# A change to a kernel

A Trainium2 kernel in raw Bass. Each change is traced through the code before it is run; then its result is given, and at the end why.

## The inputs

From the reference program:

~~~python
kernel_name = 'mk_prb_d1_jaxref_r2_8f5741'
~~~

The reference program's inputs, by name, type and shape:

~~~text
L0_attn_x: float32 [2, 4096, 512]
L0_attn_qkv_weight: float32 [1536, 512]
L0_attn_proj_weight: float32 [512, 512]
L0_attn_proj_bias: float32 [512]
L0_ffn_enc_w: float32 [512, 1024]
L0_ffn_enc_b: float32 [1024]
L0_ffn_s2c_w: float32 [1024, 64]
L0_ffn_s2c_b: float32 [64]
L0_ffn_r_w1: float32 [64, 64]
L0_ffn_r_b1: float32 [64]
L0_ffn_r_w2: float32 [64, 8]
L0_ffn_r_b2: float32 [8]
L0_ffn_e_w1: float32 [8, 64, 512]
L0_ffn_e_b1: float32 [8, 512]
L0_ffn_e_w2: float32 [8, 512, 64]
L0_ffn_e_b2: float32 [8, 64]
L0_ffn_c2s_w: float32 [64, 1024]
L0_ffn_c2s_b: float32 [1024]
L0_ffn_dec_w: float32 [1024, 512]
L0_ffn_dec_b: float32 [512]
L0_ffn_ln_g: float32 [512]
L0_ffn_ln_b: float32 [512]
~~~

## The kernel

This version passes the check below. Parts that the changes do not touch are left out, as marked.

~~~python
from contextlib import ExitStack
import concourse.bass as bass
from concourse import mybir
ALU = mybir.AluOpType
ACT = mybir.ActivationFunctionType
AX = mybir.AxisListType
F32 = mybir.dt.float32
F32R = mybir.dt.float32r
P = 128
BATCH, SEQ, DIM = 2, 4096, 512
TOK = BATCH * SEQ
BLK = 512
NB = TOK // BLK
NT = BLK // P
KC = DIM // P
HID = 1024
HC = HID // P
MOE = 64
NE = 8
EH = 512
EC = EH // P
NJ = NE * EC
HEADS, HD = 32, 16
HG = P // HD
LN_EPS = 1e-5
DEN_EPS = 1e-15
DEC_ORDER = (2, 0, 1, 3)
COLUMNS = (("enc_b", HC), ("c2s_b", HC), ("e_b1", NJ), ("r_b1", 1), ("s2c_b", 1), ("r_b2", NE))
COLS = sum(n for _, n in COLUMNS)
SMALL = P + NE + P
def wait(eng, sem, value):
    if isinstance(value, int) and value <= 0:
        return
    eng.wait_ge(sem, value)
def f32(ap):
    return ap.bitcast(F32)
class Bench:
    def __init__(self, nc, ctx, tag):
        self.nc, self.ctx, self.tag = nc, ctx, tag
    def sb(self, name, shape, dt=F32):
        return self.ctx.enter_context(self.nc.sbuf_tensor(self.tag + name, shape, dt))
    def first_use(self, name, shape):
        with self.nc.sbuf_tensor(self.tag + name, shape, F32) as t:
            return t
    def psum(self, name):
        return self.ctx.enter_context(self.nc.psum_tensor(self.tag + name, [P, 512], F32))
    def sem(self, name):
        return self.ctx.enter_context(self.nc.semaphore(self.tag + name))
def pass3(pe, out, w_hi, w_lo, x_hi, x_lo, start, stop):
    pe.matmul(out, w_hi, x_hi, start=start, stop=False)
    pe.matmul(out, w_lo, x_hi, start=False, stop=False)
    return pe.matmul(out, w_hi, x_lo, start=False, stop=stop)
class Branch:
    def __init__(self, nc, b, d):
        self.out = b.sb("out", [P, NT, DIM])
        self.gain = b.sb("ln_g", [P, DIM])
        self.half_down = b.sb("half_down", [P, NT])
        self.st, self.mv = b.sb("st2", [P, NT, 6]), b.sb("mv2", [P, NT, 2])
        self.ve, self.rs = b.sb("ve2", [P, NT]), b.sb("rs2", [P, NT])
        self.eps4, self.held = b.sb("eps4", [P, NT]), b.sb("held", [P, NT])
        self.dram = d["ffn"]
        self.dec_out, self.fstat, self.fmv, self.fve, self.frs, self.fnorm, self.scaled, self.stored = (
            b.sem(n) for n in ("dec_out", "fstat", "fmv", "fve", "frs", "fnorm", "scaled", "out_stored"))
    def hold(self, dve, k, sem, value):
        dve.wait_ge(sem, value)
        dve.memset(self.held[:, k:k + 1], 0.0)
    def stats_dve(self, dve, blk, k):
        dve.wait_ge(self.dec_out, blk * NT + DEC_ORDER.index(k) + 1)
        dve.bn_stats(self.st[:, k, :], self.out[:, k, :]).then_inc(self.fstat, 1)
        if k == NT - 1:
            self.hold(dve, 1, self.fstat, blk * NT + NT)
            for t in range(NT):
                dve.bn_aggr(self.mv[:, t, :], self.st[:, t, :]).then_inc(self.fmv, 1)
    def stats_pool(self, pool, blk):
        pool.wait_ge(self.fmv, blk * NT + NT)
        wait(pool, self.fnorm, blk * NT)
        pool.tensor_tensor(self.ve[:, :], self.mv[:, :, 1], self.eps4[:, :], ALU.add).then_inc(self.fve, 1)
        pool.wait_ge(self.fve, blk + 1)
        pool.tensor_tensor(self.rs[:, :], self.ve[:, :], self.half_down[:, :], ALU.pow).then_inc(self.frs, 1)
    def norm_dve(self, dve, blk, k):
        dve.wait_ge(self.frs, blk + 1)
        dve.wait_ge(self.fmv, blk * NT + NT)
        dve.tensor_scalar(self.out[:, k, :], self.out[:, k, :], self.mv[:, k, 0:1], self.rs[:, k:k + 1],
                          ALU.subtract, ALU.mult).then_inc(self.fnorm, 1)
    def scale_pool(self, pool, blk, k):
        pool.wait_ge(self.fnorm, blk * NT + k + 1)
        pool.tensor_tensor(self.out[:, k, :], self.out[:, k, :], self.gain[:, :], ALU.mult).then_inc(self.scaled, 1)
    def store(self, sp, blk):
        sp.wait_ge(self.scaled, blk * NT + NT)
        sp.dma_start(self.dram[bass.ds(blk * NT, NT), :, :].rearrange("t p c -> p t c"), self.out[:, :, :])\
            .then_inc(self.stored, 16)
def ffn_weights(b, branch):
    w = {}
    w["e1_raw"] = b.first_use("e1_raw", [P, NE * EH])
# ... lines 95 to 129 left out
def load_x(sp, d, w, blk):
    sp.dma_start(w["x"][:, :, :], d["x"][bass.ds(blk * NT, NT), :, :].rearrange("t p c -> p t c"))\
        .then_inc(w["x_in"], 16)
# ... lines 133 to 143 left out
        def _(sp):
            load_x(sp, d, w, 0)
            sp.wait_ge(w["x_in"], 16)
            for c in range(KC):
                sp.dma_start(w["enc_raw"][:, c, :], d["enc_w"][:, c * HID:(c + 1) * HID]).then_inc(w["enc_in"][c], 16)
            sp.dma_start(w["s2c_raw"][:, :, :], d["s2c_w"][:, :].rearrange("p (c n) -> p c n", c=HC))\
                .then_inc(w["s2c_in"], 16)
        @block.gpsimd
        def _(pool):
            pool.dma_start(small[:, :], d["small"][:, :]).then_inc(small_in, 16)
            pool.dma_start(w["cols"][:, :], d["cols"][:, :]).then_inc(cols_in, 16)
            pool.dma_start(w["ln_g"][:, :], d["ln_g"][:, :]).then_inc(gain_in, 16)
            n = 0
            def diagonal(t, base):
                nonlocal n
                wait(pool, drawn, n)
                pool.affine_select(out=t, in_=t, compare_op=ALU.not_equal, fill=1.0, base=base,
                                   pattern=[[-1, t.shape[1]]], channel_multiplier=1).then_inc(drawn, 1)
                n += 1
            pool.wait_ge(consts, 3)
            diagonal(w["ident"][:, :], 0)
            for base in (0, MOE, -MOE):
                diagonal(twicef[:, :], base)
            for base in (0, -NE):
                diagonal(pickf[:, :], base)
            pool.wait_ge(gain_in, 16)
        @block.vector
        def _(dve):
            dve.memset(w["ident"][:, :], 0.0).then_inc(consts, 1)
            dve.memset(twicef[:, :], 0.0).then_inc(consts, 1)
            dve.memset(pickf[:, :], 0.0).then_inc(consts, 1)
            dve.memset(pbf[:, :], 0.0).then_inc(consts, 1)
            dve.memset(onesf[:, :], 1.0).then_inc(consts, 1)
            dve.memset(w["half_down"][:, :], -0.5).then_inc(consts, 1)
            dve.memset(w["probs"][:, :, :], -1.0).then_inc(consts, 1)
            dve.memset(w["top2"][:, :, :], -1.0).then_inc(consts, 1)
            dve.memset(w["comb_pad"][:, :, :], 0.0).then_inc(consts, 1)
            dve.wait_ge(consts, 9)
            for r in (64, 96):
                dve.memset(pbf[r:r + 1, :], 1.0).then_inc(consts, 1)
            dve.wait_ge(consts, 11)
            dve.tensor_copy(w["pick_bias"][:, :], pbf[:, :]).then_inc(const_copied, 1)
            dve.tensor_copy(w["ones"][:, :], onesf[:, :]).then_inc(const_copied, 1)
            dve.wait_ge(small_in, 16)
            dve.tensor_copy(w["r1"][:, :], r_w1).then_inc(const_copied, 1)
            dve.tensor_copy(w["r2"][:, :], r_w2).then_inc(const_copied, 1)
            dve.tensor_copy(w["b2h"][:, :], e_b2).then_inc(const_copied, 1)
            dve.wait_ge(const_copied, 5)
            dve.tensor_tensor(w["r1"][MOE:P, :], r_w1[MOE:P, :], f32(w["r1"][MOE:P, :]),
                              ALU.subtract).then_inc(const_copied, 1)
            dve.tensor_tensor(w["r2"][MOE:P, :], r_w2[MOE:P, :], f32(w["r2"][MOE:P, :]),
                              ALU.subtract).then_inc(const_copied, 1)
            dve.tensor_tensor(w["b2l"][:, :], e_b2, f32(w["b2h"][:, :]), ALU.subtract).then_inc(const_copied, 1)
            dve.wait_ge(cols_in, 16)
            dve.tensor_scalar(w["enc_b"], w["enc_b"], 0.5, None, ALU.mult).then_inc(const_copied, 1)
            dve.tensor_scalar(w["c2s_b"], w["c2s_b"], 0.5, None, ALU.mult).then_inc(const_copied, 1)
            dve.wait_ge(drawn, 6)
            dve.tensor_copy(w["twice"][:, :], twicef[:, :]).then_inc(const_copied, 1)
            dve.tensor_copy(w["pick"][:, :], pickf[:, :]).then_inc(const_copied, 1)
            dve.wait_ge(const_copied, 12)
AHEAD = ("enc_part", "enc", "s2c", "cont")
TWO_AHEAD = ("load_x", "ln_stats", "ln_norm", "turn", "xt", "xsplit")
BEHIND = ("dec_end", "fin_stats", "fin_norm")
LAG = 4
def ffn_steps():
    at = {}
    def put(j, *steps):
        at.setdefault(j, []).extend(steps)
# ... lines 212 to 252 left out
SPLITS = ([("enc", c) for c in range(KC)] + [("s2c", 0)] + [("e1", q) for q in range(4)] + [("e2", q) for q in range(2)]
          + [("c2s", 0)] + [("dec", q) for q in range(4)])
def ffn_prologue_steps():
    def norm(i):
        return [("ln_stats", t, i) for t in range(NT)] + [("ln_norm", t, i) for t in range(NT)]
    def turns(i, *between):
        steps = []
        for c in range(KC):
            steps += [("turn", c, i), ("xt", c, i)] + [(*b, i) for b in between[c:c + 1]] + [("xsplit", c, i)]
        return steps
    def splits(*names):
        return [("split_w", n, -1) for n, (name, _) in enumerate(SPLITS) if name in names]
# ... lines 265 to 274 left out
def run_ffn(nc, d, w, branch, ahead):
    with ExitStack() as ctx:
# ... lines 277 to 340 left out
        def rounded(n):
            s = slice(n % 2 * 2, n % 2 * 2 + 2)
            return hidh[MOE:P, s, :].rearrange("p a b -> p (a b)")
# ... lines 344 to 380 left out
        def first(i):
            return isinstance(i, int) and i < 0
        def enc_bank(m, i):
            return bD[2 + m % 2] if first(i) else bD[2]
        DEC = HC - 1 + NT
        @block.sync
        def _(sp):
            def load(name, q, source):
                sp.dma_start(split_of(name, q)[0], source).then_inc(w_in[(name, q)], 16)
            def columns(name, q, n):
                return d[name][:, q * n:(q + 1) * n]
            def store_xt(blk, c):
                sp.wait_ge(xt_out, blk * KC + c + 1)
                sp.dma_start(d["xt"][:, bass.ds(blk * KC * BLK + c * BLK, BLK)],
                             xt[:, c % 2, :]).then_inc(xt_stored[c % 2], 16)
            def step(name, k, i, e):
                if name == "load_x":
                    sp.wait_ge(turned, (i + 2) * KC)
                    load_x(sp, d, w, i + 2)
                if name == "load_rest":
                    for q in range(2):
                        load("e2", q, columns("e_w2", q, 1024).rearrange("p (j n) -> p j n", n=MOE))
                    load("c2s", 0, d["c2s_w"][:, :])
                    sp.dma_start(comb_b[:, 0, :], d["dec_b"][:, :]).then_inc(dec_b_in, 16)
                    for q in range(4):
                        load("dec", q, columns("dec_w", q, 1024).rearrange("p (c n) -> p c n", n=DIM))
                if name == "xt":
                    store_xt(i + 2, k)
                if name == "fin_norm" and k == NT - 1:
                    branch.store(sp, i - 1)
                if name == "e1" and k == NJ - 1 and isinstance(i, int) and i == NB - 1:
                    sp.wait_ge(enc_done, NB * HC)
                    for h in range(2):
                        sp.wait_ge(xt_stored[h], 16 * NB * KC // 2)
                    sp.dma_start(ahead["xt"][:, 0:KC * BLK], d["xt"][:, 0:KC * BLK]).then_inc(ahead["xt_in"][0], 16)
                    sp.wait_ge(e1_done, NB * NJ)
                    for h in range(2):
                        sp.dma_start(ahead["wkv"][h], d["wkv"][h]).then_inc(ahead["wkv_in"][h], 16)
                    sp.dma_start(ahead["xt"][:, KC * BLK:2 * KC * BLK], d["xt"][:, KC * BLK:2 * KC * BLK])\
                        .then_inc(ahead["xt_in"][1], 16)
            for q in range(4):
                load("e1", q, columns("e_w1", q, 1024))
            walk(sp, step)
            for s in xt_stored:
                sp.wait_ge(s, 16 * NB * KC // 2)
        @block.tensor
        def _(pe):
            def take_e(e):
                bank, had = e
                if had is not None:
                    name, k, i = had
                    if name == "turn":
                        pe.wait_ge(xt_out, (i + 2) * KC + k + 1)
                    else:
                        pe.wait_ge(hid_out, i * NJ + k + 1)
                return bE[bank]
            def step(name, k, i, e):
# ... lines 438 to 444 left out
                elif name == "enc_part":
# ... lines 446 to 452 left out
                    if c == 0:
                        wait(pe, sp_out, blk * HC + m - (1 if first(i) else 0))
                        if m == 0:
                            wait(pe, dec_out, (i - 1) * NT + 1)
# ... lines 457 to 502 left out
                elif name == "spread":
                    pe.wait_ge(combrow_out, i + 1)
                    if k == 0:
                        wait(pe, dec_out, i * NT)
                    else:
                        pe.wait_ge(combb_out, i * NE + k)
                    pe.matmul(bD[3][:, :], w["pick"][:, k:k + 1].broadcast_to([2 * NE, P]), w["rows"][0:2 * NE, :],
# ... lines 510 to 515 left out
                elif name == "e2":
                    expert, q = divmod(k, EC)
                    pe.wait_ge(hidl_out, i * NJ + k + 1)
                    if q == 0 and expert < 2:
                        wait(pe, dec_out, (i - 1) * NT + expert + 2)
                    elif q == 0 and expert > 2:
                        pe.wait_ge(z_out, i * NE + expert - 2)
                    elif q == 0:
# ... lines 524 to 541 left out
                elif name == "dec_bias":
                    if k == 0:
                        if isinstance(i, int) and i == 0:
                            pe.wait_ge(biased, 4)
                        pe.wait_ge(z_out, i * NE + NE)
                    elif k == 2 and not (isinstance(i, int) and i == NB - 1):
                        pe.wait_ge(sp_out, (i + 2) * HC)
                    elif k == 3:
# ... lines 550 to 565 left out
        def _(act):
            def step(name, k, i, e):
                if name == "split_w":
                    act.wait_ge(w_in[SPLITS[k]], 16)
                    raw, hi, *lo = split_of(*SPLITS[k])
                    if lo:
                        act.activation(hi, raw, ACT.Copy).then_inc(wh_out, 1)
                    else:
                        wait(act, wl_out, k - 1)
                        act.activation(rounded(k), raw[MOE:P, :], ACT.Copy)
# ... lines 576 to 578 left out
                elif name == "xt":
                    blk = i + 2
                    n = blk * KC + k
                    act.wait_ge(turned, n + 1)
                    if not (isinstance(n, int) and n < 2):
                        act.wait_ge(xl_out, n - 1)
                        act.wait_ge(xt_stored[k % 2], (blk * KC // 2 + k // 2) * 16)
# ... lines 586 to 603 left out
                elif name == "rt1":
                    act.wait_ge(rt1_done, i + 1)
                    act.wait_ge(contl_out, i + 1)
                    act.activation(cont[:, :], bG[:, :], ACT.Relu, bias=w["r_b1"]).then_inc(rh_out, 1)
                elif name == "route" and k == 0:
                    act.wait_ge(route, i * 16 + 3)
                    act.activation(ex[:, :, :], lgm[:, :, :], ACT.Exp).then_inc(exp_out, 1)
                elif name == "comb_t":
                    act.wait_ge(combt_done, i + 1)
                    if isinstance(i, int) and i == 0:
                        act.wait_ge(biased, 4)
                    wait(act, dup_done, i)
# ... lines 616 to 621 left out
                elif name == "e1":
                    n = i * NJ + k
                    act.wait_ge(e1_done, n + 1)
                    if k >= 2:
                        act.wait_ge(hidl_out, n - 1)
                    else:
                        wait(act, ratel_out, (i - 1) * HC + HC - 1 + k)
                    act.activation(hid[:, k % 2, :], bE[e[0]][:, :], ACT.Relu,
                                   bias=w["e_b1"][:, k:k + 1]).then_inc(hid_out, 1)
                    if k % 2:
                        act.wait_ge(hid_out, n + 1)
                        if k >= 4:
                            act.wait_ge(e2_done, n - 3)
                        else:
                            wait(act, dec_done, i * DEC)
                        act.activation(hidh[:, k % 4, :], hid[:, k % 2, :], ACT.Copy).then_inc(hidh_act, 1)
# ... lines 638 to 640 left out
                elif name == "c2s":
                    n = i * HC + k
                    act.wait_ge(c2s_done, n + 1)
                    if k >= 2:
                        act.wait_ge(ratel_out, n - 1)
                    else:
                        act.wait_ge(hidl_out, i * NJ + NJ - 1 + k)
                        if k % 2:
# ... lines 649 to 660 left out
        def _(dve):
            def hold(k, sem, value):
                branch.hold(dve, k, sem, value)
            def split(src, hi, lo, hi_sem, lo_sem, n):
                dve.tensor_copy(hi, src).then_inc(hi_sem, 1)
                dve.wait_ge(hi_sem, n)
                dve.tensor_tensor(lo, src, f32(hi), ALU.subtract).then_inc(lo_sem, 1)
            def step(name, k, i, e):
                if name == "split_w":
                    dve.wait_ge(wh_out, k + 1)
                    raw, hi, *lo = split_of(*SPLITS[k])
                    if lo:
                        dve.tensor_tensor(lo[0], raw, f32(hi), ALU.subtract).then_inc(wl_out, 1)
                    else:
                        dve.tensor_tensor(hi[MOE:P, :], raw[MOE:P, :], f32(rounded(k)), ALU.subtract)\
                            .then_inc(wl_out, 1)
# ... lines 677 to 728 left out
                    def over(q):
                        return s4[:, q, :].unsqueeze(2).broadcast_to(wide)
                    def after(n, ins):
                        ins.then_inc(route, 1)
                        dve.wait_ge(route, r + n)
# ... lines 734 to 767 left out
                elif name == "e1":
                    n = i * NJ + k
                    if k >= 4:
                        dve.wait_ge(e2_done, n - 3)
                    else:
                        wait(dve, dec_done, i * DEC)
                    if k % 2:
                        dve.wait_ge(hidh_act, i * (NJ // 2) + k // 2 + 1)
                    else:
                        dve.wait_ge(hid_out, n + 1)
                        dve.tensor_copy(hidh[:, k % 4, :], hid[:, k % 2, :]).then_inc(hidh_dve, 1)
# ... lines 779 to 781 left out
                elif name == "z":
# ... lines 783 to 785 left out
                    if e == 0:
                        wait(dve, accl_out, i)
                        target = acc[:, :]
                    else:
                        wait(dve, acc_out, i * (NE - 2) + max(e - 2, 0))
                        target = z[:, e % 2, :]
# ... lines 792 to 802 left out
                elif name == "c2s":
                    n = i * HC + k
                    dve.wait_ge(rate_out, n + 1)
                    if k >= 4:
                        dve.wait_ge(dec_done, i * DEC + k - 3)
                    else:
                        dve.wait_ge(e2_done, i * NJ + NJ)
                    split(hid[:, k % 2, :], hidh[:, k % 4, :], hidl[:, k % 4, :], rateh_out, ratel_out, n + 1)
                elif name == "fin_stats":
                    branch.stats_dve(dve, i - 1, k)
                elif name == "fin_norm":
                    branch.norm_dve(dve, i - 1, k)
            walk(dve, step)
        @block.gpsimd
        def _(pool):
            def step(name, k, i, e):
                if name == "ln_stats" and k == NT - 1:
                    blk = i + 2
                    pool.wait_ge(xmv, blk * NT + NT)
                    wait(pool, xnorm, blk * NT)
                    pool.tensor_tensor(ve[:, :], mv[:, :, 1], eps[:, :], ALU.add).then_inc(xve, 1)
                    pool.wait_ge(xve, blk + 1)
                    pool.tensor_tensor(rs[:, :], ve[:, :], w["half_down"][:, :], ALU.pow).then_inc(xrs, 1)
                elif name == "fin_stats" and k == NT - 1:
                    branch.stats_pool(pool, i - 1)
                elif name == "fin_norm":
                    branch.scale_pool(pool, i - 1, k)
                elif name == "z" and 0 < k < NE - 1:
                    e = k
                    pool.wait_ge(z_out, i * NE + e + 1)
                    wait(pool, acc_out, i * (NE - 2) + e - 1)
                    pool.tensor_tensor(acc[:, :], acc[:, :], z[:, e % 2, :], ALU.add).then_inc(acc_out, 1)
            pool.memset(eps[:, :], LN_EPS).then_inc(xeps, 1)
            pool.memset(eps4[:, :], 4 * LN_EPS).then_inc(xeps, 1)
            pool.wait_ge(xeps, 2)
            walk(pool, step)
VW = 2 * P + 2
# ... lines 840 to 843 left out
    def then(ins):
        nonlocal done
        done += 1
        ins.then_inc(kv["closed"], 1)
        dve.wait_ge(kv["closed"], done)
    then(dve.tensor_tensor(num[:, :, :], total[:, :, 0:P], total[:, :, P:2 * P], ALU.add))
    then(dve.tensor_tensor(numm[:, :, :], num[:, :, :],
                           mask[:, :, :].rearrange("p a b -> p (a b)").unsqueeze(1).broadcast_to([P, KC, P]),
                           ALU.mult))
    then(dve.tensor_copy(numh[:, :, :], numm[:, :, :]))
    then(dve.tensor_tensor(numl[:, :, :], numm[:, :, :], f32(numh[:, :, :]), ALU.subtract))
    then(dve.tensor_tensor(den[:, :, :], mask[:, :, 0:1].rearrange("p a b -> p (a b)").unsqueeze(1)
                           .broadcast_to([P, KC, HG]),
                           total[:, :, 2 * P:2 * P + 1].broadcast_to([P, KC, HG]), ALU.mult))
    then(dve.tensor_copy(denh[:, :, :], den[:, :, :]))
    for g in range(KC):
        a, z = g * HG, (g + 1) * HG
        then(dve.tensor_copy(stationary[:, g, a:z], f32(denh[:, g, :])))
        then(dve.tensor_tensor(stationary[:, g, 64 + a:64 + z], den[:, g, :], f32(denh[:, g, :]), ALU.subtract))
def run_keyvalue(nc, d, kv, att, branch, ahead):
    with ExitStack() as ctx:
        b = Bench(nc, ctx, "k_")
        raw = [ahead["wkv"][i].rearrange("p (c n) -> p c n", c=KC) for i in range(2)]
        wkh, wkl = b.sb("wkh", [P, KC, DIM], F32R), b.sb("wkl", [P, KC, DIM], F32R)
        wvh, wvl = b.sb("wvh", [P, KC, DIM], F32R), b.sb("wvl", [P, KC, DIM], F32R)
        xt = [ahead["xt"][:, i * KC * BLK:(i + 1) * KC * BLK].rearrange("p (c n) -> p c n", c=KC) for i in range(2)]
        xh = [b.sb(f"xh{i}", [P, KC, BLK], F32R) for i in range(2)]
        xl = [b.sb(f"xl{i}", [P, KC, BLK], F32R) for i in range(2)]
        aw = [b.sb(f"aw{i}", [P, KC, DIM]) for i in range(2)]
        kh, kl = b.sb("kh", [P, 2, DIM], F32R), b.sb("kl", [P, 2, DIM], F32R)
        v = b.sb("v", [P, 2, KC, VW], F32R)
        onesf = b.sb("onesf", [P, 2, KC, 2])
        total, mask = kv["total"], kv["mask"]
        zerof = b.sb("zerof", [P, KC * P])
        bK, bV = [b.psum(f"K{i}") for i in range(2)], [b.psum(f"V{i}") for i in range(2)]
        bA = [b.psum(f"A{g}") for g in range(KC)]
        w_in, x_in = ahead["wkv_in"], ahead["xt_in"]
        aw_in = [b.sem(f"aw_in{i}") for i in range(2)]
        awh_out, awl_out = b.sem("awh_out"), b.sem("awl_out")
        wh_out, wl_out, consts, ready = (b.sem(n) for n in ("wh_out", "wl_out", "consts", "ready"))
        xh_out, xl_out, k_done, v_done, vk_done = (b.sem(n) for n in ("xh_out", "xl_out", "k_done", "v_done", "vk_done"))
        kh_out, kl_out, vh_out, vl_out = (b.sem(n) for n in ("kh_out", "kl_out", "vh_out", "vl_out"))
        summed, cleared = b.sem("summed"), b.sem("cleared")
        PAIRS = NB // 2
        PER_SEQ = PAIRS // BATCH
        TP = 2 * NT
        block = ctx.enter_context(nc.Block())
        @block.sync
        def _(sp):
            for k in range(2):
                sp.dma_start(aw[k][:, :, :], d["wqp"][k].rearrange("p (c n) -> p c n", c=KC))\
                    .then_inc(aw_in[k], 16)
            branch.store(sp, NB - 1)
            with sp.Fori(1, PAIRS) as p:
                for h in range(2):
                    sp.wait_ge(xl_out, ((p - 1) * 2 + h + 1) * KC)
                    sp.dma_start(xt[h][:, :, :], d["xt"][:, bass.ds((p * 2 + h) * KC * BLK, KC * BLK)]
                                 .rearrange("p (c n) -> p c n", c=KC)).then_inc(x_in[h], 16)
            sp.dma_start(att["xt"][:, :, :], d["xt"][:, 0:KC * BLK].rearrange("p (c n) -> p c n", c=KC))\
                .then_inc(att["xt_in"], 16)
            sp.wait_ge(branch.stored, 16 * NB)
        @block.gpsimd
        def _(pool):
            pool.memset(onesf[:, :, :, :], 1.0).then_inc(consts, 1)
            pool.memset(zerof[:, :], 0.0).then_inc(consts, 1)
            pool.memset(total[:, :, :], 0.0).then_inc(consts, 1)
            pool.memset(mask[:, :, :], 1.0).then_inc(consts, 1)
            pool.wait_ge(consts, 4)
            pool.affine_select(out=mask[:, :, :], in_=mask[:, :, :], compare_op=ALU.is_ge, fill=0.0, base=0,
                               pattern=[[-HD, HG], [0, HD]], channel_multiplier=1).then_inc(consts, 1)
            pool.wait_ge(consts, 5)
            pool.affine_select(out=mask[:, :, :], in_=mask[:, :, :], compare_op=ALU.is_ge, fill=0.0, base=HD - 1,
                               pattern=[[HD, HG], [0, HD]], channel_multiplier=-1).then_inc(consts, 1)
            branch.stats_pool(pool, NB - 1)
            for t in range(NT):
                branch.scale_pool(pool, NB - 1, t)
        @block.scalar
        def _(act):
            for c in range(KC):
                for k, t in enumerate((wkh, wvh)):
                    act.wait_ge(w_in[k], 16)
                    act.activation(t[:, c, :], raw[k][:, c, :], ACT.Copy).then_inc(wh_out, 1)
            def tile(n, j):
                act.wait_ge(k_done, n + 1)
                if isinstance(n, int):
                    wait(act, vk_done, n - 1)
                else:
                    act.wait_ge(vk_done, n - 1)
                act.activation(kh[:, j % 2, :], bK[j % 2][:, :], ACT.Relu).then_inc(kh_out, 1)
                act.wait_ge(v_done, n + 1)
                act.activation(v[:, j % 2, :, 0:P], bV[j % 2][:, :].rearrange("p (g f) -> p g f", g=KC), ACT.Relu)\
                    .then_inc(vh_out, 1)
            for j in range(TP):
                tile(j, j)
                k, c = divmod(j, KC)
                act.wait_ge(aw_in[k], 16)
                act.activation(att["w"][k][0][:, c, :], aw[k][:, c, :], ACT.Copy).then_inc(awh_out, 1)
            with act.Fori(1, PAIRS) as p:
                for j in range(TP):
                    tile(p * TP + j, j)
        @block.tensor
        def _(pe):
            def project(n, j):
                h, t = divmod(j, NT)
                s = slice(t * P, (t + 1) * P)
                for c in range(KC):
                    a, z = c == 0, c == KC - 1
                    if isinstance(n, int) and n == 0:
                        pe.wait_ge(xl_out, c + 1)
                        pe.wait_ge(wl_out, 2 * c + 2)
                    if c == 0:
                        wait(pe, kl_out, n - 1)
                        wait(pe, vl_out, n - 1)
                    pe.matmul(bK[j % 2][:, :], xh[h][:, c, s], wkh[:, c, :], start=a, stop=False)
                    pe.matmul(bK[j % 2][:, :], xh[h][:, c, s], wkl[:, c, :], start=False, stop=False)
                    pe.matmul(bV[j % 2][:, :], xh[h][:, c, s], wvh[:, c, :], start=a, stop=False)
                    pe.matmul(bV[j % 2][:, :], xh[h][:, c, s], wvl[:, c, :], start=False, stop=False)
                    mk = pe.matmul(bK[j % 2][:, :], xl[h][:, c, s], wkh[:, c, :], start=False, stop=z)
                    if z:
                        mk.then_inc(k_done, 1)
                    mv = pe.matmul(bV[j % 2][:, :], xl[h][:, c, s], wvh[:, c, :], start=False, stop=z)
                mv.then_inc(v_done, 1)
            def outer(n, j, p):
                if isinstance(n, int) and n == 0:
                    pe.wait_ge(ready, 2)
                pe.wait_ge(kl_out, n + 1)
                pe.wait_ge(vl_out, n + 1)
                if j == 0:
                    wait(pe, summed, p * KC)
                for g in range(KC):
                    s = slice(g * P, (g + 1) * P)
                    pe.matmul(bA[g][:, 0:VW], kh[:, j % 2, s], v[:, j % 2, g, :], start=(j == 0), stop=False)
                    m = pe.matmul(bA[g][:, 0:VW], kl[:, j % 2, s], v[:, j % 2, g, :], start=False, stop=(j == TP - 1))
                m.then_inc(vk_done, 1)
            def pair(p):
                for j in range(TP + 1):
                    if j < TP:
                        if j % NT == 0 and not (j == 0 and isinstance(p, int)):
                            pe.wait_ge(xl_out, (p * 2 + j // NT + 1) * KC)
                        project(p * TP + j, j)
                    if j:
                        outer(p * TP + j - 1, j - 1, p)
            pair(0)
            with pe.Fori(1, PAIRS) as p:
                pair(p)
        @block.vector
        def _(dve):
            def split_x(p, h, c, n):
                if c == 0:
                    dve.wait_ge(x_in[h], p * 16 + 16)
                    wait(dve, v_done, (p - 1) * TP + (h + 1) * NT)
                dve.tensor_copy(xh[h][:, c, :], xt[h][:, c, :]).then_inc(xh_out, 1)
                dve.wait_ge(xh_out, n + 1)
                dve.tensor_tensor(xl[h][:, c, :], xt[h][:, c, :], f32(xh[h][:, c, :]), ALU.subtract)\
                    .then_inc(xl_out, 1)
            def tile(n, j):
                dve.wait_ge(kh_out, n + 1)
                dve.scalar_tensor_tensor(out=kl[:, j % 2, :], in0=bK[j % 2][:, :], scalar=0.0,
                                         in1=f32(kh[:, j % 2, :]), op0=ALU.max, op1=ALU.subtract).then_inc(kl_out, 1)
                dve.wait_ge(vh_out, n + 1)
                dve.scalar_tensor_tensor(out=v[:, j % 2, :, P:2 * P],
                                         in0=bV[j % 2][:, :].rearrange("p (g f) -> p g f", g=KC), scalar=0.0,
                                         in1=f32(v[:, j % 2, :, 0:P]), op0=ALU.max, op1=ALU.subtract)\
                    .then_inc(vl_out, 1)
            def pair(p, more):
                for j in range(TP):
                    tile(p * TP + j, j)
                    if isinstance(p, int) and p == 0:
                        k, c = divmod(j, KC)
                        dve.wait_ge(awh_out, j + 1)
                        high, low = att["w"][k]
                        dve.tensor_tensor(low[:, c, :], aw[k][:, c, :], f32(high[:, c, :]), ALU.subtract)\
                            .then_inc(awl_out, 1)
                    if more and j >= NT:
                        split_x(p + 1, 0, j - NT, (p + 1) * 2 * KC + j - NT)
                dve.wait_ge(vk_done, p * TP + TP)
                for g in range(KC):
                    dve.wait_ge(summed, p * KC + g)
                    dve.tensor_tensor(total[:, g, :], bA[g][:, 0:VW], total[:, g, :], ALU.add).then_inc(summed, 1)
                if more:
                    for c in range(KC):
                        split_x(p + 1, 1, c, (p + 1) * 2 * KC + KC + c)
            for c in range(KC):
                split_x(0, 0, c, c)
                for k, (high, low) in enumerate(((wkh, wkl), (wvh, wvl))):
                    dve.wait_ge(wh_out, 2 * c + k + 1)
                    dve.tensor_tensor(low[:, c, :], raw[k][:, c, :], f32(high[:, c, :]), ALU.subtract)\
                        .then_inc(wl_out, 1)
            dve.wait_ge(consts, 6)
            dve.tensor_copy(v[:, :, :, 2 * P:VW], onesf[:, :, :, :]).then_inc(ready, 1)
            for s in range(BATCH):
                m = dve.tensor_copy(kv["den"][s][:, :, :], zerof[:, :].rearrange("p (c n) -> p c n", c=KC))
            m.then_inc(ready, 1)
            for t in range(NT):
                branch.stats_dve(dve, NB - 1, t)
            for c in range(2):
                split_x(0, 1, c, KC + c)
            for t in range(NT):
                branch.norm_dve(dve, NB - 1, t)
            for c in range(2, KC):
                split_x(0, 1, c, KC + c)
            for s in range(BATCH):
                first = s * PER_SEQ
                if s == 0:
                    pair(0, True)
                    with dve.Fori(1, PER_SEQ) as p:
                        pair(p, True)
                else:
                    with dve.Fori(first, PAIRS - 1) as p:
                        pair(p, True)
                    pair(PAIRS - 1, False)
                if s == 0:
                    dve.wait_ge(summed, PER_SEQ * KC)
                    close_sequence(dve, kv, 0)
                    dve.memset(total[:, :, :], 0.0).then_inc(cleared, 1)
                    dve.wait_ge(cleared, 1)
def run_attention(nc, d, kv, att, out_dram):
    with ExitStack() as ctx:
        b = Bench(nc, ctx, "a_")
        (wqh, wql), (wph, wpl) = att["w"]
        bias2, bias = b.sb("bias2", [P, 2, DIM]), b.sb("bias", [P, DIM])
        fan, fanf = b.sb("fan", [64, KC, P], F32R), b.sb("fanf", [64, KC, P])
        xt = att["xt"]
        xh, xl = b.sb("xh", [P, KC, BLK], F32R), b.sb("xl", [P, KC, BLK], F32R)
        qh, ql = b.sb("qh", [P, KC, BLK], F32R), b.sb("ql", [P, KC, BLK], F32R)
        ah, al = b.sb("ah", [P, KC, BLK], F32R), b.sb("al", [P, KC, BLK], F32R)
        at, rb = b.sb("at", [P, 2, BLK]), b.sb("rb", [P, 2, BLK])
        dlow, dsum = b.sb("dlow", [HEADS, BLK]), b.sb("dsum", [HEADS, BLK])
        rc, rc2 = b.sb("rc", [HEADS, BLK]), b.sb("rc2", [2 * HEADS, BLK], F32R)
        x, y, f = b.sb("x", [P, NT, DIM]), b.sb("y", [P, NT, DIM]), b.sb("f", [P, NT, DIM])
        bQ, bN = [b.psum(f"Q{i}") for i in range(2)], [b.psum(f"N{i}") for i in range(2)]
        bR, bDen = b.psum("R"), b.psum("Den")
        bP = [b.psum(f"P{i}") for i in range(2)]
        sem = b.sem
        vec_in, xt_in, f_in = sem("vec_in"), att["xt_in"], sem("f_in")
        x_in = [sem(f"x_in{t}") for t in range(NT)]
        stored = [sem(f"stored{t}") for t in range(NT)]
        consts, ready = sem("consts"), sem("ready")
        xh_out, xl_out, q_done, qh_out, ql_out = (sem(n) for n in ("xh_out", "xl_out", "q_done", "qh_out", "ql_out"))
        den_done, dlow_out, dsum_out, rc_out, rch_out, rcl_out = (sem(n) for n in (
            "den_done", "dlow_out", "dsum_out", "rc_out", "rch_out", "rcl_out"))
        fan_done, num_done, rb_out, at_out, ah_out, al_out = (sem(n) for n in (
            "fan_done", "num_done", "rb_out", "at_out", "ah_out", "al_out"))
        proj_done, y_out, xf_out, xfb_out = sem("proj_done"), sem("y_out"), sem("xf_out"), sem("xfb_out")
        def blocks(eng, body):
            half = NB // BATCH
            body(0, 0, attend=False)
            body(1, 0)
            with eng.Fori(2, half) as i:
                body(i, 0)
            body(half, 0)
            with eng.Fori(half + 1, NB - 1) as i:
                body(i, 1)
            body(NB - 1, 1, more=False)
            body(NB, 1, more=False, ahead=False)
        block = ctx.enter_context(nc.Block())
        @block.sync
        def _(sp):
            def load_xt(i):
                sp.dma_start(xt[:, :, :], d["xt"][:, bass.ds(i * KC * BLK, KC * BLK)]
                             .rearrange("p (c n) -> p c n", c=KC)).then_inc(xt_in, 16)
            def load_x(j, t):
                sp.dma_start(x[:, t, :], d["x"][bass.ds(j * NT + t, 1), :, :].rearrange("t p c -> (t p) c"))\
                    .then_inc(x_in[t], 16)
            def load_f(j):
                sp.dma_start(f[:, :, :], d["ffn"][bass.ds(j * NT, NT), :, :].rearrange("t p c -> p t c"))\
                    .then_inc(f_in, 16)
            sp.dma_start(bias2[:, :, :], d["bias2"][:, :, :]).then_inc(vec_in, 16)
            for t in range(NT):
                load_x(0, t)
            load_f(0)
            def body(i, s, ahead=True, attend=True, more=True):
                if more:
                    sp.wait_ge(xl_out, i * KC + KC)
                    load_xt(i + 1)
                if attend:
                    j = i - 1
                    if ahead:
                        sp.wait_ge(xf_out, j * NT + NT)
                        load_f(j + 1)
                    for t in range(NT):
                        sp.wait_ge(y_out, j * NT + t + 1)
                        sp.dma_start(out_dram[bass.ds(j * NT + t, 1), :, :].rearrange("t p c -> (t p) c"),
                                     y[:, t, :]).then_inc(stored[t], 16)
                        if ahead:
                            load_x(j + 1, t)
            blocks(sp, body)
            for t in range(NT):
                sp.wait_ge(stored[t], 16 * NB)
        @block.gpsimd
        def _(pool):
            pool.memset(fanf[:, :, :], 1.0).then_inc(consts, 1)
            n = 1
            for half in range(2):
                v = fanf[32 * half:32 * half + 32, :, :]
                for cm, st, base in ((-HD, 1, 0), (HD, -1, HD - 1)):
                    pool.wait_ge(consts, n)
                    pool.affine_select(out=v, in_=v, compare_op=ALU.is_ge, fill=0.0, base=base,
                                       pattern=[[st * P, KC], [st, P]], channel_multiplier=cm).then_inc(consts, 1)
                    n += 1
            pool.wait_ge(consts, 5)
            pool.wait_ge(vec_in, 16)
            pool.tensor_tensor(bias[:, :], bias2[:, 0, :], bias2[:, 1, :], ALU.add).then_inc(consts, 1)
            pool.wait_ge(consts, 6)
            def body(i, s, ahead=True, attend=True, more=True):
                if attend:
                    j = i - 1
                    pool.wait_ge(f_in, j * 16 + 16)
                    for t in range(NT):
                        pool.wait_ge(x_in[t], j * 16 + 16)
                        pool.tensor_tensor(x[:, t, :], x[:, t, :], f[:, t, :], ALU.add).then_inc(xf_out, 1)
                        pool.wait_ge(xf_out, j * NT + t + 1)
                        pool.tensor_tensor(x[:, t, :], x[:, t, :], bias[:, :], ALU.add).then_inc(xfb_out, 1)
            blocks(pool, body)
        @block.scalar
        def _(act):
            def split_x(i):
                act.wait_ge(xt_in, i * 16 + 16)
                wait(act, q_done, i * KC)
                for c in range(KC):
                    act.activation(xh[:, c, :], xt[:, c, :], ACT.Copy).then_inc(xh_out, 1)
            split_x(0)
            def body(i, s, ahead=True, attend=True, more=True):
                for m in range(KC):
                    if attend:
                        n = (i - 1) * KC + m
                        act.wait_ge(fan_done, n + 1)
                        wait(act, at_out, n - 1)
                        act.activation(rb[:, m % 2, :], bR[:, :], ACT.Copy).then_inc(rb_out, 1)
                    if ahead:
                        n = i * KC + m
                        act.wait_ge(q_done, n + 1)
                        if attend:
                            act.wait_ge(num_done, (i - 1) * KC + m + 1)
                        act.activation(qh[:, m, :], bQ[m % 2][:, :], ACT.Relu).then_inc(qh_out, 1)
                    if attend:
                        n = (i - 1) * KC + m
                        act.wait_ge(at_out, n + 1)
                        wait(act, proj_done, (i - 1) * NT)
                        act.activation(ah[:, m, :], at[:, m % 2, :], ACT.Copy).then_inc(ah_out, 1)
                if more:
                    split_x(i + 1)
                if ahead:
                    act.wait_ge(den_done, i + 1)
                    wait(act, dsum_out, i)
                    act.activation(dlow[:, :], bDen[64:64 + HEADS, :], ACT.Copy).then_inc(dlow_out, 1)
                    act.wait_ge(rc_out, 2 * i + 2)
                    wait(act, fan_done, i * KC)
                    act.activation(rc2[0:HEADS, :], rc[:, :], ACT.Copy).then_inc(rch_out, 1)
            blocks(act, body)
        @block.tensor
        def _(pe):
            def attention(i, m, s):
                n = (i - 1) * KC + m
                pe.wait_ge(rcl_out, i)
                wait(pe, rb_out, n)
                pe.matmul(bR[:, :], fan[:, m, :], rc2[:, :], start=True, stop=True).then_inc(fan_done, 1)
                wait(pe, at_out, n - 1)
                pass3(pe, bN[m % 2][:, :], kv["numh"][s][:, m, :], kv["numl"][s][:, m, :],
                      qh[:, m, :], ql[:, m, :], True, True).then_inc(num_done, 1)
            def query(i, m):
                n = i * KC + m
                wait(pe, ql_out, n - 1)
                for c in range(KC):
                    if m == 0:
                        pe.wait_ge(xl_out, i * KC + c + 1)
                    o = slice(m * P, (m + 1) * P)
                    k = pass3(pe, bQ[m % 2][:, :], wqh[:, c, o], wql[:, c, o], xh[:, c, :], xl[:, c, :],
                              c == 0, c == KC - 1)
                k.then_inc(q_done, 1)
            def denominators(i, s):
                if isinstance(i, int) and i == NB // BATCH:
                    s = 1
                pe.wait_ge(ql_out, i * KC + KC)
                wait(pe, dsum_out, i)
                if isinstance(i, int) and i == 0:
                    pe.wait_ge(kv["closed"], BATCH * (6 + 2 * KC))
                for g in range(KC):
                    pe.matmul(bDen[:, :], kv["den"][s][:, g, :], qh[:, g, :], start=(g == 0), stop=False)
                    k = pe.matmul(bDen[:, :], kv["den"][s][:, g, :], ql[:, g, :], start=False, stop=(g == KC - 1))
                k.then_inc(den_done, 1)
            def body(i, s, ahead=True, attend=True, more=True):
                if isinstance(i, int) and i == 1:
                    pe.wait_ge(ready, 1)
                for m in range(KC):
                    if ahead:
                        query(i, m)
                    if attend:
                        attention(i, m, s)
                if attend:
                    for t in range(NT):
                        n = (i - 1) * NT + t
                        wait(pe, y_out, n - 1)
                        for g in range(KC):
                            if t == 0:
                                pe.wait_ge(al_out, (i - 1) * KC + g + 1)
                            o = slice(t * P, (t + 1) * P)
                            pe.matmul(bP[t % 2][:, :], ah[:, g, o], wph[:, g, :], start=(g == 0), stop=False)
                            pe.matmul(bP[t % 2][:, :], ah[:, g, o], wpl[:, g, :], start=False, stop=False)
                            k = pe.matmul(bP[t % 2][:, :], al[:, g, o], wph[:, g, :], start=False, stop=(g == KC - 1))
                        k.then_inc(proj_done, 1)
                        if t == 0 and ahead:
                            denominators(i, s)
                else:
                    denominators(i, s)
            blocks(pe, body)
        @block.vector
        def _(dve):
            def split_x(i, c):
                dve.wait_ge(xh_out, i * KC + c + 1)
                dve.tensor_tensor(xl[:, c, :], xt[:, c, :], f32(xh[:, c, :]), ALU.subtract).then_inc(xl_out, 1)
            def out_tile(i, t):
                j = i - 1
                dve.wait_ge(proj_done, j * NT + t + 1)
                dve.wait_ge(xfb_out, j * NT + t + 1)
                wait(dve, stored[t], j * 16)
                dve.tensor_tensor(y[:, t, :], bP[t % 2][:, :], x[:, t, :], ALU.add).then_inc(y_out, 1)
            def reciprocals(i, half):
                o = slice(half * BLK // 2, (half + 1) * BLK // 2)
                dve.reciprocal(rc[:, o], dsum[:, o]).then_inc(rc_out, 1)
            def body(i, s, ahead=True, attend=True, more=True):
                for m in range(KC):
                    if attend:
# ... lines 1267 to 1278 left out
                    if attend:
                        n = (i - 1) * KC + m
                        dve.wait_ge(ah_out, n + 1)
                        dve.tensor_tensor(al[:, m, :], at[:, m % 2, :], f32(ah[:, m, :]), ALU.subtract)\
                            .then_inc(al_out, 1)
                if more:
                    split_x(i + 1, 0)
                    split_x(i + 1, 1)
                if attend:
                    out_tile(i, 0)
                if more:
                    split_x(i + 1, 2)
                if ahead:
                    dve.wait_ge(dlow_out, i + 1)
# ... lines 1293 to 1302 left out
                if attend:
                    out_tile(i, 2)
                if more:
                    split_x(i + 1, 3)
                if ahead:
                    dve.wait_ge(rch_out, i + 1)
# ... lines 1309 to 1312 left out
            for c in range(KC):
                split_x(0, c)
            close_sequence(dve, kv, 1)
            dve.wait_ge(consts, 5)
            dve.tensor_copy(fan[:, :, :], fanf[:, :, :]).then_inc(ready, 1)
            blocks(dve, body)
def build(nc, d, out_dram):
    d = dict(d)
    d["xt"] = nc.dram_tensor("xt_scratch", [P, NB * KC * BLK], F32).ap()
    d["ffn"] = nc.dram_tensor("ffn_scratch", [TOK // P, P, DIM], F32).ap()
    with ExitStack() as ctx:
        b = Bench(nc, ctx, "")
        branch = Branch(nc, Bench(nc, ctx, "b_"), d)
        over = Bench(nc, ctx, "over_").first_use("ffn", [P, NE * EH + KC * HID])
        ahead = {"wkv": [over[:, k * KC * DIM:(k + 1) * KC * DIM] for k in range(2)],
                 "xt": over[:, NE * EH:NE * EH + KC * HID],
                 "wkv_in": [b.sem(f"wkv_in{k}") for k in range(2)], "xt_in": [b.sem(f"xt_in{h}") for h in range(2)]}
        with ExitStack() as inner:
            w = ffn_weights(Bench(nc, inner, "w_"), branch)
            ffn_constants(nc, d, w)
            run_ffn(nc, d, w, branch, ahead)
        b.sb("over_keyvalue", [P, NE * EH + KC * HID])
        kv = {"numh": [b.sb(f"numh{s}", [P, KC, P], F32R) for s in range(BATCH)],
# ... lines 1336 to 1341 left out
        att = {"w": [(b.sb(n + "h", [P, KC, DIM], F32R), b.sb(n + "l", [P, KC, DIM], F32R)) for n in ("wq", "wp")],
               "xt": b.sb("xt", [P, KC, BLK]), "xt_in": b.sem("att_xt_in")}
        run_keyvalue(nc, d, kv, att, branch, ahead)
        run_attention(nc, d, kv, att, out_dram)
def kernel(**inputs):
# ... lines 1347 to 1350 left out
    def chunked(m):
        c = m.shape[0] // P
        return m.reshape(c, P, -1).transpose(1, 0, 2).reshape(P, -1)
    def every(v):
        return np.broadcast_to(v.reshape(1, -1), (P, v.size))
    def twice(m):
        return np.concatenate([m, m], axis=0)
# ... lines 1358 to 1366 left out
    host = {
# ... lines 1368 to 1374 left out
        "small": np.concatenate([twice(np.concatenate([a["r_w1"], a["r_w1"]], axis=1)), twice(a["r_w2"]),
                                 np.tile(np.concatenate([a["e_b2"], a["e_b2"]], axis=1), (P // NE, 1))], axis=1),
# ... lines 1377 to 1385 left out
    for name, v in host.items():
        v = np.ascontiguousarray(v)
        arrays[f"in_{name}"] = v
        d[name] = nc.dram_tensor(f"in_{name}", v.shape, mybir.dt.from_np(v.dtype), kind="ExternalInput").ap()
    out = nc.dram_tensor("out_y", (TOK // P, P, DIM), F32, kind="ExternalOutput").ap()
# ... lines 1391 to 1394 left out
~~~

## The check

Each version is built for the chip and then run in the instruction-level simulator with its race detector on. The run must end, and the outputs must be finite and agree with the reference within bounds. A version can fail by a data race, a semaphore race, a deadlock, NaN or inf, wrong values, a read of memory that it has not written, or a refusal by the build. The simulator fills memory that was never written with NaN and refuses most reads of bytes that still belong to an earlier tile.

## Change 1, to the kernel above

~~~diff
--- before.py
+++ after.py
@@ -893,7 +893,6 @@
             for k in range(2):
                 sp.dma_start(aw[k][:, :, :], d["wqp"][k].rearrange("p (c n) -> p c n", c=KC))\
                     .then_inc(aw_in[k], 16)
-            branch.store(sp, NB - 1)
             with sp.Fori(1, PAIRS) as p:
                 for h in range(2):
                     sp.wait_ge(xl_out, ((p - 1) * 2 + h + 1) * KC)
@@ -901,6 +900,7 @@
                                  .rearrange("p (c n) -> p c n", c=KC)).then_inc(x_in[h], 16)
             sp.dma_start(att["xt"][:, :, :], d["xt"][:, 0:KC * BLK].rearrange("p (c n) -> p c n", c=KC))\
                 .then_inc(att["xt_in"], 16)
+            branch.store(sp, NB - 1)
             sp.wait_ge(branch.stored, 16 * NB)
         @block.gpsimd
         def _(pool):
@@ -1014,15 +1014,19 @@
                         high, low = att["w"][k]
                         dve.tensor_tensor(low[:, c, :], aw[k][:, c, :], f32(high[:, c, :]), ALU.subtract)\
                             .then_inc(awl_out, 1)
-                    if more and j >= NT:
+                        if j < NT:
+                            branch.stats_dve(dve, NB - 1, j)
+                        elif j == NT:
+                            for t in range(NT):
+                                branch.norm_dve(dve, NB - 1, t)
+                    if j < NT:
+                        split_x(p, 1, j, p * 2 * KC + KC + j)
+                    elif more:
                         split_x(p + 1, 0, j - NT, (p + 1) * 2 * KC + j - NT)
                 dve.wait_ge(vk_done, p * TP + TP)
                 for g in range(KC):
                     dve.wait_ge(summed, p * KC + g)
                     dve.tensor_tensor(total[:, g, :], bA[g][:, 0:VW], total[:, g, :], ALU.add).then_inc(summed, 1)
-                if more:
-                    for c in range(KC):
-                        split_x(p + 1, 1, c, (p + 1) * 2 * KC + KC + c)
             for c in range(KC):
                 split_x(0, 0, c, c)
                 for k, (high, low) in enumerate(((wkh, wkl), (wvh, wvl))):
@@ -1034,14 +1038,6 @@
             for s in range(BATCH):
                 m = dve.tensor_copy(kv["den"][s][:, :, :], zerof[:, :].rearrange("p (c n) -> p c n", c=KC))
             m.then_inc(ready, 1)
-            for t in range(NT):
-                branch.stats_dve(dve, NB - 1, t)
-            for c in range(2):
-                split_x(0, 1, c, KC + c)
-            for t in range(NT):
-                branch.norm_dve(dve, NB - 1, t)
-            for c in range(2, KC):
-                split_x(0, 1, c, KC + c)
             for s in range(BATCH):
                 first = s * PER_SEQ
                 if s == 0:
~~~

### Trace

1. Hunks in order.
 - Sync: `branch.store(sp, NB - 1)` moves from before the `Fori` loads to after the `att["xt"]` load. Touches `branch.out`, `d["ffn"]`, `scaled`, `stored`.
 - Vector `pair`, p = 0 only: adds `stats_dve` for block 15 at j = 0..3 and four `norm_dve` at j = 4 (`st`, `mv`, `rs`, `out`, `held`, `fstat`, `fmv`, `fnorm`).
 - Vector `pair`, every p: `split_x(p, 1, j, p*2*KC+KC+j)` for j < 4 (`xh[1]`, `xl[1]`, `xt[1]`, `x_in[1]`, `v_done`, `xh_out`, `xl_out`). The `split_x(p+1, 0, ...)` for j >= 4 stays.
 - Vector `pair` end: the `split_x(p + 1, 1, ...)` loop goes.
 - Vector prologue: the stats, norms and four splits of `xt[1]` for pair 0 go.
 Constants: NB 16, PAIRS 8, PER_SEQ 4, TP 8, NT = KC = 4.

2. Does the new sync order leave any reader of `d["ffn"]` too early? The store still waits `self.scaled, blk * NT + NT` = 64, and then `sp.wait_ge(branch.stored, 16 * NB)` = 256 ends the stream. The attention stage's `load_f` comes in the next Block on the same queue, after that wait. Only the full total 256 is waited for, which the stores of both block 14 and block 15 must complete.

3. Can the store hold up a load, or a load the store? The loop waits only on `xl_out`, which vector increments without any wait on `stored` in this stage. The store waits on Pool, whose chain is `stats_pool` (`fmv` >= 64, `fnorm` >= 60) and `scale_pool` (`fnorm` >= 61..64). Neither needs sync. No cycle arises through this queue alone.

4. Counts of `xl_out`. Prologue: (0,0,c) gives 1..4. Pair 0, j = 0..3: (0,1,j), n = 4..7, gives 5..8. j = 4..7: (1,0), n = 8..11, gives 9..12. Pair 1, j < 4: n = 1*8+4+j = 12..15, gives 13..16. Pair 4: j < 4 gives 37..40. Pair 7: n = 60..63, gives 61..64, and j >= 4 does nothing since `more` is False. The order of halves (0,0), (0,1), (1,0), (1,1) is unchanged, so `dve.wait_ge(xh_out, n + 1)` always names the copy just issued. This also closes the same-engine read of `xh` after its write, which the Trainium skill (VectorE: DVE Perf Modes) says needs a semaphore.

5. Does tensor start at half 1 before it is split? `pe.wait_ge(xl_out, (p * 2 + j // NT + 1) * KC)` at j = 4 asks for 8 at p = 0, 16 at p = 1, 64 at p = 7. These values arrive exactly after the fourth half-1 split. At j = 0, p = 1 it asks for 12, reached at pair 0, j = 7. At p = 7 it asks for 60, reached in pair 6.

6. Is there a deadlock, now that vector splits half 1 between tiles? In pair p, vector needs `tile` j = 3 before the last split. That needs `kh_out` for n = 8p+3; scalar needs `k_done` n+1 and `vk_done` >= n-1, so project j = 3 and outer j = 1. Tensor issues project 3 and outer 2 before its j = 4 wait. Project 3 needs `kl_out` and `vl_out` >= 8p+2, from tile j = 1. Outer 2 needs tile j = 2. All are issued by vector before tile 3. Then the split at j = 3 releases tensor for project 4, and vector's tile 4 waits only after that. For outer j = 0, `summed` >= p*KC comes from the end of pair p-1. No cycle.

7. The extra work in pair 0. At j = 0, `awh_out` >= 1 follows scalar's `tile(0, 0)`, then `stats_dve(…, 0)` waits on `dec_out`, filled in the preceding stage. At j = 3, the hold waits `fstat` >= 64, four `bn_aggr` bring `fmv` to 64. Pool passes `consts` 4 and 5 by its own increments, then computes `frs` = 16. At j = 4, vector's norms wait `frs` >= 16. Pool needs `fnorm` >= 60 before this, already there from blocks 0..14. Tensor meanwhile does not need those norms to reach project 4. Closed.

8. Are the statistics read and written safely? Stats at j = 0..3 all precede the norms at j = 4 and `fstat` was waited at 64 before `bn_aggr`, so the norms' in-place writes to `out` follow completed reads. `mv` is covered by `dve.wait_ge(self.fmv, blk * NT + NT)`, `rs` by `frs`. The scale waits `fnorm` >= 60+k+1, written per tile. The interleaved splits and tiles touch none of `st`, `mv`, `held`.

9. Is `xh[1]`/`xl[1]` overwritten while tensor reads it? `wait(dve, v_done, (p - 1) * TP + (h + 1) * NT)` with h = 1 is 0 at p = 0 (skipped; no reader yet), 8 at p = 1, 56 at p = 7. Value 8p means all eight projections of pair p-1 ended, and the `v_done` increment sits on the last matmul of each. Matmuls complete in program order on TensorE (the Trainium skill, TensorE: Matmul & The Clock Gate), so the K matmuls reading `xl[1]` are also done. For half 0 of p+1 the wait is 8p+4, as before, and covers project 0..3 of pair p.

10. Does a load overwrite `xt[1]` before the split reads it, or arrive too late? Sync for p, h = 1 waits `xl_out` >= 8p: 8 at p = 1, met at pair 0, j = 3; 56 at p = 7, met in pair 6, j = 3. `xl_out` for each chunk follows the `xh` copy via the `xh_out` wait, so both readers of `xt[1]` are finished. The split waits `x_in[1]` >= 16p+16, only one load per half being in flight. For h = 0 the threshold is 8p-4, reached at pair p-1's predecessor, or in the prologue (4) for p = 1. The split of (p, 0) runs in pair p-1, after that load, so nothing waits in a ring.

11. Sequence boundary. After pair 3, `xl_out` is 36: half 0 of pair 4 is ready, half 1 is not. Previously it was 40. `close_sequence` (partly left out) is waited through `closed` on vector itself; the printed part does not touch `xh` or `xl`. Tensor may run ahead to project at p = 4, but its outer j = 0 waits for tile 0's `kl_out`, which follows the `cleared` wait. `total` is touched only by vector here. Final `summed` is 32 as before.

12. PSUM: `bA` reads keep `vk_done` >= 8p+8, and writes keep `summed` >= 4p. `bK`/`bV` reuse keeps the `kl_out`, `vl_out` >= n-1 waits, scalar before vector through `kh_out` and `vh_out`. Moving splits alters none of these, since splits use SBUF only.

13. Loop traces: within `Fori`, `p` is not an int, so the stats block is emitted only in `pair(0, True)`, once. The new `if j < NT` is outside that test, so each of the eight pairs splits half 1, the last included. The `(p - 1) * TP + 8` expression goes through `wait_ge` as a register value, the same kind of expression as before. All instructions keep their old operand shapes, so no new legality question arises.

14. Weighing: counts, buffer reuse and cross-engine waits all hold through first, middle and last trips. The riskiest new access is the half-1 split inside the running pair, overwriting `xh[1]` while tensor projects half 0; it is closed by the `v_done` wait in `split_x`, with tensor's j = 4 `xl_out` wait on the other side. The forecast is a pass with matching values.

Verdict before the run: it passes the check (chance of passing: 93 in 100).

### Result

The version passed the check.

## Why change 1 passed

A near version deadlocked:

~~~text
DeadlockException: Deadlock detected!
simulate(): machine quiescent with 8 timeline(s) still parked — deadlock:
  Core 0: DVE waits for SP, SP waits for PL, PL waits for DVE.
  The program has branches, so an instruction said to be still to come may never run.
  Core 0: DVE is stuck at I-6728 (EventSemaphore, just before kernel.py:995): xt_in0 (Sem110) is 16 and must be >= 32. SP I-5825 (DMACopy, kernel.py:900) would add 16, but comes 5 instructions after I-5802, where SP is stuck.
  Core 0: SP is stuck at I-5802 (DMACopy, kernel.py:90): b_scaled (Sem106) is 61 and must be >= 64. PL I-5862 (TensorTensor, kernel.py:87) would add 1, but PL is stuck at it; 2 more instructions would add to it.
[cut]
~~~

From that version to this one:

~~~diff
--- before.py
+++ after.py
@@ -894,5 +894,4 @@
                 sp.dma_start(aw[k][:, :, :], d["wqp"][k].rearrange("p (c n) -> p c n", c=KC))\
                     .then_inc(aw_in[k], 16)
-            branch.store(sp, NB - 1)
             with sp.Fori(1, PAIRS) as p:
                 for h in range(2):
@@ -902,4 +901,5 @@
             sp.dma_start(att["xt"][:, :, :], d["xt"][:, 0:KC * BLK].rearrange("p (c n) -> p c n", c=KC))\
                 .then_inc(att["xt_in"], 16)
+            branch.store(sp, NB - 1)
             sp.wait_ge(branch.stored, 16 * NB)
         @block.gpsimd
@@ -1016,9 +1016,11 @@
                             .then_inc(awl_out, 1)
                         if j < NT:
-                            split_x(0, 1, j, KC + j)
                             branch.stats_dve(dve, NB - 1, j)
-                        else:
-                            branch.norm_dve(dve, NB - 1, j - NT)
-                    if more and j >= NT:
+                        elif j == NT:
+                            for t in range(NT):
+                                branch.norm_dve(dve, NB - 1, t)
+                    if j < NT:
+                        split_x(p, 1, j, p * 2 * KC + KC + j)
+                    elif more:
                         split_x(p + 1, 0, j - NT, (p + 1) * 2 * KC + j - NT)
                 dve.wait_ge(vk_done, p * TP + TP)
@@ -1026,7 +1028,4 @@
                     dve.wait_ge(summed, p * KC + g)
                     dve.tensor_tensor(total[:, g, :], bA[g][:, 0:VW], total[:, g, :], ALU.add).then_inc(summed, 1)
-                if more:
-                    for c in range(KC):
-                        split_x(p + 1, 1, c, (p + 1) * 2 * KC + KC + c)
             for c in range(KC):
                 split_x(0, 0, c, c)
~~~

The easiest place to break is where vector waits for the second load of `xt[0]` while block 15's norms are due. In `pair(0, True)` at j = 4, `split_x(1, 0, 0, 8)` waits `x_in[0]` >= 32. In the near version sync had `branch.store(sp, NB - 1)` ahead of that load, and the store waits `scaled` >= 64. Pool can scale only after `fnorm`, and vector issued one `norm_dve` per tile, j = 4..7.

So one norm ran and Pool brought `b_scaled` to 61. Vector then stuck with `xt_in0` at 16, needing 32. The remaining three norms lay behind that wait, and the load behind the store. This is the message's DVE, SP, PL cycle.

The passing version cuts it twice. The store now follows the `Fori` loads, which wait only on `xl_out` (4 for the first, set in the prologue). The loop `for t in range(NT): branch.norm_dve(dve, NB - 1, t)` at j = 4 also issues all four norms before the split. By the code either cut alone would suffice; neither was tried alone (not run).

The deciding rule comes from the code and the message: each queue stops at an unmet wait, so nothing behind that wait may be needed to meet it. `sp.wait_ge(branch.stored, 16 * NB)` still ends the sync block after the later store.

On a chip. No chip run of this version is shown, and a pass in the simulator leaves that open.

The trace in hindsight. The forecast was right. Step 3 decided it, with step 10: the loads wait only on `xl_out`, with thresholds 8p-4 and 8p, and the store's chain through Pool and vector needs from sync only loads issued ahead of it, such as those of `aw` behind `awh_out`; the "Neither needs sync" of step 3 holds for Pool's own waits. Step 7 adds that the norms need `frs` = 16, which Pool produces without them. The recounts hold: 64, 60, 36 after pair 3, 56 at p = 7. Step 3 did not spell out that vector waits on the loads, the edge that closed the near version's cycle; step 10 supplies it. Step 11 touched the partly left-out `close_sequence` and leaned on its printed part. The pass settles, for the simulator, the doubts about overwriting `xh[1]` and about deadlock from splitting half 1 between tiles.

To carry over. When work on one queue is interleaved with waits for loads, check whether a store ahead of those loads on the issuing queue waits, through any third engine, for work the first queue has yet to issue.
